# A change to a kernel

A Trainium2 kernel in raw Bass. Each change is traced through the code before it is run; then its result is given, and at the end why.

## The inputs

From the reference program:

~~~python
kernel_name = 'mk_decoder_postln_d2_seqx_r4_3f0a8c'
~~~

The reference program's inputs, by name, type and shape:

~~~text
x: float32 [8, 256, 512]
ctx_1024: float32 [8, 256, 256]
fside_BxSx2_0: float32 [8, 256, 2]
mask_BxS2_bf1: bool [8, 256]
L0_attn_Wq: float32 [2048, 512]
L0_attn_Wkv: float32 [256, 512]
L0_attn_Wkvh: float32 [32, 512]
L0_attn_Wg: float32 [32, 512]
L0_attn_Wout: float32 [512, 2048]
L0_xattn_Wq: float32 [512, 512]
L0_xattn_Wkv: float32 [256, 1024]
L0_xattn_Wout: float32 [512, 512]
L0_xattn_bout: float32 [512]
L0_ffn_gate_w: float32 [8, 512]
L0_ffn_w_up: float32 [1408, 512]
L0_ffn_w_gate: float32 [1408, 512]
L0_ffn_w_down: float32 [512, 1408]
L0_ffn_up_A: float32 [8, 16, 512]
L0_ffn_up_B: float32 [8, 1408, 16]
L0_ffn_gate_A: float32 [8, 16, 512]
L0_ffn_gate_B: float32 [8, 1408, 16]
L0_ffn_down_A: float32 [8, 16, 1408]
L0_ffn_down_B: float32 [8, 512, 16]
L1_attn_Wq: float32 [512, 512]
L1_attn_Wk: float32 [512, 128]
L1_attn_Wv: float32 [512, 128]
L1_attn_Wo: float32 [512, 512]
L1_attn_bo: float32 [512]
L1_xattn_Wq: float32 [512, 2048]
L1_xattn_Wk: float32 [256, 1024]
L1_xattn_Wv: float32 [256, 1024]
L1_xattn_Wo: float32 [2048, 512]
L1_ffn_w1: float32 [2048, 512]
L1_ffn_g1: float32 [512]
L1_ffn_w2: float32 [2048, 512]
L1_ffn_g2: float32 [512]
L1_ffn_w3: float32 [512, 2048]
L1_ffn_g3: float32 [2048]
~~~

## The kernel

This version passes the check below. Parts that the changes do not touch are left out, as marked.

~~~python
from contextlib import ExitStack
import numpy as np
import concourse.bass as bass
from concourse import mybir
F32 = mybir.dt.float32
F16 = mybir.dt.float16
BF16 = mybir.dt.bfloat16
U8 = mybir.dt.uint8
U32 = mybir.dt.uint32
ALU = mybir.AluOpType
ACT = mybir.ActivationFunctionType
X_AXIS = mybir.AxisListType.X
P = 128
B = 8
N = 256
NT = N // P
E = 512
KE = E // P
# ... lines 19 to 30 left out
class Steps:
    def __init__(self, eng, counter, b):
        self.eng, self.counter, self.b, self.n = eng, counter, b, 0
    def done(self, ins):
        ins.then_inc(self.counter.handle, 1)
        self.n += 1
        self.eng.wait_ge(*self.counter.count(self.b, self.n))
    def check(self):
        assert self.n == self.counter.per_seq, (self.n, self.counter.per_seq)
class Scope:
# ... lines 41 to 51 left out
    def sb(self, name, shape, dt):
        return self.stack.enter_context(self.nc.sbuf_tensor(f"{self.tag}_{name}", shape, dt))
    def counter(self, name, per_seq):
        self.counters.append(Counter(self.sem(name), per_seq))
        return self.counters[-1]
    def sem(self, name):
        self.sems.append(self.stack.enter_context(self.nc.semaphore(f"{self.tag}_{name}")))
        return self.sems[-1]
# ... lines 60 to 65 left out
def three(pe, out, a_hi, a_lo, b_hi, b_lo, first, last):
    pe.matmul(out, a_hi, b_hi, start=first, stop=False, skip_group_check=True)
    pe.matmul(out, a_hi, b_lo, start=False, stop=False, skip_group_check=True)
    return pe.matmul(out, a_lo, b_hi, start=False, stop=last, skip_group_check=True)
def load_and_split(nc, sc, G, pieces):
    flat = []
    for src, hi, lo in pieces:
# ... lines 73 to 76 left out
        for k0 in range(0, k, step):
            for c0 in range(0, n, width):
                at = (slice(None), slice(k0, min(k, k0 + step)), slice(c0, c0 + width))
                flat.append((src[at], hi[at], lo[at], p, at[1].stop - k0, width))
    NSTAGE = min(G.NSTAGE, len(flat))
    landed = [sc.sem(f"w_landed{i}") for i in range(NSTAGE)]
    hi_done, lo_done = sc.sem("w_hi"), sc.sem("w_lo")
    with nc.sbuf_tensor(f"{sc.tag}_stage", [P, NSTAGE, G.STAGE], F32) as stage, nc.Block() as block:
# ... lines 85 to 87 left out
        def _(sp):
            for i, (src, hi, lo, p, k, n) in enumerate(flat):
                if i >= NSTAGE:
                    sp.wait_ge(lo_done, i - NSTAGE + 1)
                sp.dma_start(staged(i, p, k, n), src).then_inc(landed[i % NSTAGE], 16)
        @block.scalar
        def _(act):
            for i, (src, hi, lo, p, k, n) in enumerate(flat):
                act.wait_ge(landed[i % NSTAGE], 16 * (i // NSTAGE + 1))
                act.copy(hi, staged(i, p, k, n)).then_inc(hi_done, 1)
        @block.vector
        def _(dve):
            for i, (src, hi, lo, p, k, n) in enumerate(flat):
                dve.wait_ge(hi_done, i + 1)
                dve.tensor_tensor(lo, staged(i, p, k, n), hi, ALU.subtract).then_inc(lo_done, 1)
# ... lines 103 to 123 left out
def x_low(dve, b, s, xT, banks):
    for n in range(NT):
        dve.wait_ge(*s.x_hi.count(b, n + 1))
        at = slice(n * P, (n + 1) * P)
        dve.tensor_tensor(xT[1][:, :, at], banks[n][:, :].rearrange("p (k t) -> p k t", k=KE), xT[0][:, :, at],
                          ALU.subtract).then_inc(s.x_lo.handle, 1)
# ... lines 130 to 149 left out
def normalize(dve, s, b, n, G):
    x_tile = G.x[:, bass.ds(b * NT + n, 1), :]
    dve.wait_ge(*s.rstd_ready.count(b, n + 1))
    dve.tensor_scalar(x_tile, G.r[:, n:n + 1, :], G.mv[:, n, 0:1], G.rstd[:, n:n + 1],
                      ALU.subtract, ALU.mult).then_inc(s.x_done.handle, 1)
# ... lines 155 to 163 left out
def attn0(nc, G, W):
    H, D = 16, 128
    QC = 4
    HC = H // QC
    NS = 2
    NPB = 3
    with Scope(nc, "a0") as sc:
# ... lines 171 to 199 left out
        prob = sc.sb("prob", [P, NPB, NT, N], F32)
# ... lines 201 to 203 left out
        pT = [sc.sb(f"pT{i}", [P, 2, NT, N], F16) for i in range(2)]
# ... lines 205 to 236 left out
        consts = sc.sem("consts")
        SB, Y = G.psS, G.psP
        sc.start_counters()
        with nc.Block() as block:
# ... lines 241 to 279 left out
            def _(pe):
# ... lines 281 to 286 left out
                for b in range(B):
# ... lines 288 to 331 left out
                    def scores(h):
                        if h >= NS:
                            pe.wait_ge(*s.e_ready.count(b, h - NS + 1))
                        S = SB[h % NS]
# ... lines 336 to 382 left out
            def _(act):
                x_high(act, 0, s, xT, G.psS)
                for b in range(B):
                    for n in range(NT):
                        act.wait_ge(*s.pr_ready.count(b, n + 1))
                        act.copy(v[0][:, n, :], G.psS[n][:, D:2 * D]).then_inc(s.v_hi.handle, 1)
# ... lines 389 to 408 left out
                    def expo(h):
                        act.wait_ge(*s.m_ready.count(b, h + 1))
                        if h >= NPB:
                            act.wait_ge(*s.t_ready.count(b, G_P + h - NPB + 1))
                        S, r = SB[h % NS], h % NPB
                        act.activation(prob[:, r, 0, 0:P], S[:, 0:P], ACT.Exp, bias=negmax[:, r, 0:1],
                                       accum_out=sums[:, r, 0:1])
                        act.activation(prob[:, r, 1, :], S[:, N:2 * N], ACT.Exp, bias=negmax[:, r, 1:2],
                                       accum_out=sums[:, r, 1:2]).then_inc(s.e_ready.handle, 1)
# ... lines 418 to 426 left out
                    def hi_o(h):
                        act.wait_ge(*s.o_ready.count(b, h + 1))
                        act.copy(oT[0][:, h, :], G.psO[h % 2][:, 0:N]).then_inc(s.o_hi.handle, 1)
# ... lines 430 to 438 left out
            def _(dve):
# ... lines 440 to 442 left out
                for b in range(B):
                    steps = Steps(dve, s.chain, b)
                    def lo(g, out_lo, out_hi, src):
                        dve.wait_ge(*s.t_hi.count(b, g + 1))
                        dve.tensor_tensor(out_lo, src, out_hi, ALU.subtract).then_inc(s.t_lo.handle, 1)
# ... lines 448 to 470 left out
                    def lo_q(j):
                        n, c = divmod(j, QC)
                        at = (slice(None), slice(c * HC, (c + 1) * HC), slice(n * P, (n + 1) * P))
# ... lines 474 to 498 left out
                    for j in range(8):
                        n, c = divmod(j, QC)
                        at = (slice(None), slice(c * HC, (c + 1) * HC), slice(n * P, (n + 1) * P))
                        lo(G_K + j, kT[1][at], kT[0][at], G.psT[j % 2][:, :].rearrange("p (k t) -> p k t", k=HC))
                    def rowmax(h):
                        S, r = SB[h % NS], h % NPB
                        dve.wait_ge(*s.s_ready.count(b, h + 1))
                        if h >= NPB:
                            dve.wait_ge(*s.e_ready.count(b, h - NPB + 1))
                        dve.tensor_reduce(negmax[:, r, 0:1], S[:, 0:P], X_AXIS, ALU.max, negate=True)
                        dve.tensor_reduce(negmax[:, r, 1:2], S[:, N:2 * N], X_AXIS, ALU.max, negate=True)\
                            .then_inc(s.m_ready.handle, 1)
# ... lines 511 to 539 left out
                    for n in range(NT):
                        normalize(dve, s, b, n, G)
                    steps.check()
# ... lines 543 to 554 stand in the diff
        @block.vector
        def _(dve):
            count = 0
            dve.wait_ge(landed, 16)
            for j in range(4):
                out = ang[:, 0, :, :].rearrange("p t (a j) -> p t a j", a=2)[:, :, :, j]
                last = dve.tensor_scalar(out, pos[:, :, :], float(np.float32(10000.0) ** np.float32(-j / 4)), None,
                                         ALU.mult)
            def then(ins):
                nonlocal count
                count += 1
                ins.then_inc(step, 1)
# ... lines 567 to 586 left out
        def _(act):
            act.wait_ge(step, 7)
            act.activation(trig[:, :, :, :], ang[:, :, :, :], ACT.Sin).then_inc(sin_done, 1)
def small_attention(nc, G, W, tag, H, D, KVH, causal, from_ctx, wq_dram, wkv_dram, wo_dram, bias_dram, at):
    GD = 4 * D
    HB = P // GD
    QB, KB = H // HB, KVH // HB
    KW = KVH * D
    VW = D + 1
# ... lines 596 to 602 stand in the diff
    SCALE = float(1.0 / np.sqrt(D))
    KSRC = KC if from_ctx else KE
    KH = H if HB > 1 else KVH
    with Scope(nc, tag) as sc:
        wq = [sc.sb(f"wq{i}", [P, KE, E], F16) for i in range(2)]
        wkv = [sc.sb(f"wkv{i}", [P, KSRC, 2 * KW], F16) for i in range(2)]
# ... lines 609 to 618 left out
        if from_ctx:
            xattn0_tables(nc, sc, G, W, rope)
        xT = [sc.sb(f"xT{i}", [P, KE, N], F16) for i in range(2)]
        oT = [sc.sb(f"oT{i}", [P, KE, N], F16) for i in range(2)]
        qS = sc.sb("qS", [P, 2, QB, N], F16)
# ... lines 624 to 632 stand in the diff
        SB, ST, OB, PB = G.psS, G.psT, G.psO, G.psP
        s = Names()
        s.bank_ready, s.bank_act, s.bank_dve = sc.sem("bank_ready"), sc.sem("bank_act"), sc.sem("bank_dve")
        s.hi_done, s.v_done = sc.sem("hi_done"), sc.sem("v_done")
        s.s_ready, s.m_done, s.slot_done = sc.sem("s_ready"), sc.sem("m_done"), sc.sem("slot_done")
# ... lines 638 to 646 stand in the diff
                   (("k", 0, KB), ("k", 1, KB), ("q", 0, QB), ("q", 1, QB)) for b0 in range(0, nb, 8)]
        assert len(sk_uses) == len(at["sk"])
        FIRST, LAST = -H, (B + 1) * H + 5
        def pieces_at(t):
            i, slot = divmod(t, H)
            out = []
            for kind, n in (("x", 0), ("x", 1), *kv_kinds, ("q", 0), ("q", 1)):
                if at[f"{kind}{n}"] == slot and 0 <= i + 1 < B:
                    out.append((kind, i + 1, n))
            for j, place in enumerate(at["sk"]):
                if place == slot and 0 <= i + 1 < B:
                    out.append(("sk", i + 1, j))
            for g in range(NG):
                b, rest = divmod(t - at["peak"] - g * GH, H)
                if rest == 0 and 0 <= b + 1 < B:
                    out.append(("peak", b + 1, g))
            for kind in ("o", "y"):
                for n in range(NT):
                    if at[f"{kind}{n}"] == slot and 0 <= i - 1 < B:
                        out.append((kind, i - 1, n))
            return out
# ... lines 668 to 674 stand in the diff
            for kind, b, n in pieces_at(t):
                who = frees_bank(kind, n)
# ... lines 677 to 683 stand in the diff
        def is_free(kind, b, n):
            return freed[use[kind, b, n]]
        def peak_head(t):
            b, h = divmod(t - at["S"], H)
            return (b + 1, h) if 0 <= b + 1 < B else None
# ... lines 689 to 694 stand in the diff
            return max(use["sk", b, j] for j, u in enumerate(sk_uses) if u[0] == kind)
        with nc.Block() as block:
            @block.sync
# ... lines 698 to 700 left out
                sp.wait_ge(s.landed, 16)
            @block.gpsimd
            def _(pool):
# ... lines 704 to 727 stand in the diff
                                pool.wait_ge(s.x_done, NT * (b - 1) + n + 1)
                            pool.tensor_tensor(G.r[:, n, :], G.x[:, b * NT + n, :], bias[:, :], ALU.add)\
                                .then_inc(s.r_biased, 1)
                    for kind, b, n in pieces_at(t - 3):
# ... lines 732 to 736 left out
            def _(pe):
                def project(b, kind, n):
# ... lines 739 to 741 left out
                    if kind in ("q", "kv"):
                        pe.wait_ge(*is_free("x", b, n))
# ... lines 744 to 754 left out
                                            G.x[:, b * NT + n, k * P:(k + 1) * P], G.ident[:, :])
                    last.then_inc(s.bank_ready, 1)
                def turn_stack(b, j):
# ... lines 758 to 763 stand in the diff
                    flat = st.rearrange("p h a d -> p (h a d)")
                    bank = bank_of("sk", b, j)[:, :].bitcast(F16)
                    for i in range(nb):
                        last = pe.transpose(bank[:, i * P:(i + 1) * P], flat[:, (b0 + i) * P:(b0 + i + 1) * P],
                                            G.ident_h[:, :])
                    last.then_inc(s.bank_ready, 1)
                def turn_peaks(b, g):
                    pe.wait_ge(s.slot_done, NG * b + g + 1)
                    bank = bank_of("peak", b, g)[:, :].bitcast(F16)
# ... lines 773 to 784 left out
                def output(b, n):
                    pe.wait_ge(*is_free("o", b, n))
# ... lines 787 to 793 left out
                def scores(b, h):
                    a = b * H + h
                    if h == 0:
                        for j in range(len(sk_uses)):
                            pe.wait_ge(*is_free("sk", b, j))
                    if a >= 2:
                        pe.wait_ge(s.m_done, a - 1)
                    S, first = SB[a % 2], 0
                    for n in range(NT):
                        w = (n + 1) * P if causal else N
                        last = pe.matmul(S[:, first:first + w], qS[:, b % 2, h // HB, n * P:(n + 1) * P],
                                         kS[:, b % 2, k_of(h), 0:w], start=True, stop=not causal,
                                         skip_group_check=True)
# ... lines 807 to 811 left out
                def scores_turned(b, h):
                    c = b * H + h
                    if h % GH == 0:
                        pe.wait_ge(*is_free("peak", b, h // GH))
                    if c >= 2:
                        pe.wait_ge(s.e_done, c - 1)
                    S = ST[c % 2]
                    for m in range(NT):
                        q0 = m * P if causal else 0
                        out = S[:, m * N:m * N + N - q0]
                        last = pe.matmul(out, kS[:, b % 2, k_of(h), m * P:(m + 1) * P], qS[:, b % 2, h // HB, q0:N],
                                         start=True, stop=not causal, skip_group_check=True)
                        if causal:
                            last = pe.matmul(S[:, m * N:m * N + P], G.causal[:, :], G.ident_b[:, :],
                                             start=False, stop=True, skip_group_check=True)
                    last.then_inc(s.st_ready, 1)
# ... lines 828 to 838 stand in the diff
                        out = OB[j % 2][:, (n * GH + h % GH) * VW:(n * GH + h % GH + 1) * VW]
# ... lines 840 to 849 stand in the diff
                    if 0 <= t < B * H:
                        scores_turned(*divmod(t, H))
                    if (found := pv_head(t)) is not None:
                        pv(*found)
                    for kind, b, n in pieces_at(t):
# ... lines 855 to 868 left out
            def move_stack(copy, b, j):
                kind, n, b0, nb = sk_uses[j]
                src = bank_of("sk", b, j)[:, :].bitcast(F16)[:, 0:nb * P].rearrange("p (k t) -> p k t", k=nb)
# ... lines 872 to 876 left out
                out = kS[:, b % 2, HB * b0:HB * (b0 + nb), rows].rearrange("p (j e) n -> p j e n", e=HB)
                copy(out[0:GD, :, 0, :], src[0:GD])
                return copy(out[GD:P, :, 1, :], src[GD:P])
            @block.scalar
            def _(act):
                def expo(b, h):
# ... lines 883 to 889 stand in the diff
                        act.wait_ge(s.bank_ready, use["peak", b - 2, NG - 1] + 1)
                def k_stack_is_free(b):
                    if b:
                        act.wait_ge(s.bank_ready, last_sk(b - 1, "k") + 1)
                def stack_hi(b, kind, n, src, scale):
                    heads = H if kind == "q" else KVH
                    out = q_stack[:, b % 2, n, :, 0:3:2, :] if kind == "q" else k_stack[:, n, :, 0:2, :]
                    view = src.rearrange("p (h d) -> p h d", d=D)
                    act.mul(out[:, :, 0, :], view, scale)
                    return act.mul(out[:, :, 1, :], view, scale)
# ... lines 900 to 910 stand in the diff
                        if kind in ("x", "o", "v", "kv", "peak") or turned_stack or (kind == "q" and not from_ctx):
                            bank = bank_of(kind, b, n)
                            act.wait_ge(s.bank_ready, use[kind, b, n] + 1)
                        if kind in ("x", "o"):
                            if kind == "x" and b:
                                act.wait_ge(s.bank_ready, use["q" if from_ctx else "kv", b - 1, NT - 1] + 1)
                                act.wait_ge(s.bank_ready, use["q", b - 1, NT - 1] + 1)
                            if kind == "o" and b:
                                act.wait_ge(s.bank_ready, use["y", b - 1, NT - 1] + 1)
                            hi = xT[0] if kind == "x" else oT[0]
# ... lines 921 to 927 stand in the diff
                            value(b, n, bank[:, KW:2 * KW]).then_inc(s.v_done, 1)
                        elif kind == "q" and not from_ctx:
                            q_stack_is_free(b)
                            stack_hi(b, "q", n, bank[:, :], SCALE).then_inc(s.hi_done, 1)
                        elif turned_stack:
                            if b >= 2:
                                act.wait_ge(s.st_ready, H * (b - 1))
                            move_stack(act.copy, b, n).then_inc(s.bank_act, 1)
                        elif kind == "peak":
# ... lines 937 to 943 stand in the diff
                            stack_hi(b, kind, n, part[:, unit(b, kind, n) % 2, 0, :], 1.0).then_inc(s.rot_hi, 1)
            @block.vector
            def _(dve):
                chained = [0]
                def step(ins):
                    chained[0] += 1
                    ins.then_inc(s.chain, 1)
                    dve.wait_ge(s.chain, chained[0])
                def rowmax(b, h):
                    a = b * H + h
                    dve.wait_ge(s.s_ready, a + 1)
                    S = SB[a % 2][:, 0:EW].rearrange("p (r m) -> p r m", r=PIECES)
                    dve.tensor_reduce(peak[:, h, :], S, X_AXIS, ALU.max).then_inc(s.m_done, 1)
                def fill_slots(b, g):
                    heads = slice(g * GH, (g + 1) * GH)
                    dve.wait_ge(s.m_done, b * H + (g + 1) * GH)
                    if causal:
                        step(dve.tensor_tensor(peak[:, heads, 1], peak[:, heads, 1], peak[:, heads, 2], ALU.max))
                    dve.tensor_scalar(q_stack[:, b % 2, :, heads, 3, 0], peak[:, heads, 0:NT].rearrange("p h n -> p n h"),
                                      -1.0 / SHIFT, None, ALU.mult).then_inc(s.slot_done, 1)
                def rotate_parts(b, kind, n):
# ... lines 965 to 967 left out
                    if u >= 2:
                        dve.wait_ge(s.stack_ready, u - 1)
# ... lines 970 to 974 left out
                    out = part[:, u % 2, 1, :].rearrange("p (h j e) -> p h j e", j=D // 2, e=2)
                    sin = tab[:, 1, :, :].rearrange("p a (j e) -> p a j e", e=2)
                    dve.tensor_tensor(out[:, :, :, 0], pairs[:, :, :, 1],
                                      sin[:, :, :, 0].broadcast_to([P, H, D // 2]), ALU.mult)
                    dve.tensor_tensor(out[:, :, :, 1], pairs[:, :, :, 0],
# ... lines 980 to 985 stand in the diff
                    rows = slice(n * P, (n + 1) * P)
                    if kind in ("x", "o"):
                        hi, lo = xT if kind == "x" else oT
                        ins = dve.tensor_tensor(lo[:, :, rows], bank[:, :].rearrange("p (k t) -> p k t", k=KE),
                                                hi[:, :, rows], ALU.subtract)
                    elif kind == "q":
                        st = q_stack[:, b % 2, n, :, :, :]
# ... lines 993 to 1000 stand in the diff
                def rows_of(b, g):
                    j = NG * b + g
                    dve.wait_ge(s.pv_done, b * H + (g + 1) * GH)
                    O = OB[j % 2][:, 0:NT * GH * VW].rearrange("p (n h d) -> p n h d", n=NT, h=GH)
                    if j:
                        dve.wait_ge(s.rows_done, j)
                    dve.reciprocal(inv[:, :, :], O[:, :, :, D]).then_inc(s.inv_ready, 1)
                    dve.wait_ge(s.inv_ready, j + 1)
                    if g == 0 and b:
                        dve.wait_ge(s.bank_ready, use["o", b - 1, NT - 1] + 1)
                    dve.tensor_tensor(o_rows[:, :, g * GH * D:(g + 1) * GH * D].rearrange("p n (h d) -> p n h d", d=D),
                                      O[:, :, :, 0:D], inv[:, :, :].rearrange("p n (h a) -> p n h a", a=1)
                                      .broadcast_to([P, NT, GH, D]), ALU.mult).then_inc(s.rows_done, 1)
                def measure(b, n):
# ... lines 1015 to 1018 left out
                    dve.wait_ge(*is_free("y", b, n))
# ... lines 1020 to 1023 left out
                def normalize(b, n):
                    dve.wait_ge(s.rstd_ready, NT * b + n + 1)
                    dve.tensor_scalar(G.x[:, b * NT + n, :], G.r[:, n, :], G.mv[:, n, 0:1], G.rstd[:, n:n + 1],
                                      ALU.subtract, ALU.mult).then_inc(s.x_done, 1)
                if HB > 1:
# ... lines 1029 to 1043 stand in the diff
                        elif kind == "sk" and n % 2 == 0:
                            dve.wait_ge(s.bank_ready, use[kind, b, n] + 1)
                            if b >= 2:
                                dve.wait_ge(s.st_ready, H * (b - 1))
# ... lines 1048 to 1053 stand in the diff
                        if kind == "y":
                            normalize(b, n)
# ... lines 1056 to 1068 stand in the diff
    NE, R = 8, 16
    NU = 4
    with Scope(nc, "f0") as sc:
        def pair(name, shape):
            return [sc.sb(f"{name}{i}", shape, F16) for i in range(2)]
# ... lines 1074 to 1145 left out
        consts = sc.sem("consts")
        sc.start_counters()
        with nc.Block() as block:
# ... lines 1149 to 1178 left out
            def _(pe):
                turn_x(pe, 0, s, G, xcur, G.psS)
                for b in range(B):
# ... lines 1182 to 1194 left out
                    for n in range(NT):
                        at = slice(n * P, (n + 1) * P)
# ... lines 1197 to 1226 left out
                    for i in range(TH_ + 3):
# ... lines 1228 to 1234 left out
                        if i == 1:
                            pe.wait_ge(*s.wts_ready.count(b, 1))
                            pe.matmul(G.psO[1][:, 0:NE], G.ident_h[:, :], G.ident_h[:, 0:NE], start=True, stop=True)
                            for j in range(2):
                                for part in range(2):
                                    last = pe.matmul(G.psO[1][:, j * N:(j + 1) * N], row_pick[:, j, :],
                                                     wts[part][:, :], start=part == 0, stop=part == 1,
                                                     skip_group_check=True)
# ... lines 1243 to 1252 left out
                        if i >= 3:
# ... lines 1254 to 1261 left out
                            for n in range(NT):
                                at = slice(n * P, (n + 1) * P)
# ... lines 1264 to 1267 left out
                    for n in range(NT):
                        at = slice(n * P, (n + 1) * P)
# ... lines 1270 to 1272 left out
            def _(act):
                x_high(act, 0, s, xT, G.psS)
                for b in range(B):
# ... lines 1276 to 1281 left out
                    for i in range(TH_ + 2):
# ... lines 1283 to 1297 left out
                        if i >= 2:
# ... lines 1299 to 1301 left out
                            act.copy(chs[0][:, t % 2, :, :], ch[:, t % 2, :, :]).then_inc(s.ch_hi.handle, 1)
                    x_high(act, b + 1, s, xT, G.psS)
            @block.vector
            def _(dve):
                dve.wait_ge(consts, 32)
                x_low(dve, 0, s, xT, G.psS)
                for b in range(B):
# ... lines 1309 to 1343 left out
                    for i in range(TH_ + 2):
# ... lines 1345 to 1354 left out
                        if i >= 2:
                            t = i - 2
                            dve.wait_ge(*s.ch_hi.count(b, t + 1))
                            dve.tensor_tensor(chs[1][:, t % 2, :, :], ch[:, t % 2, :, :], chs[0][:, t % 2, :, :],
                                              ALU.subtract).then_inc(s.ch_lo.handle, 1)
# ... lines 1360 to 1372 left out
def xattn1(nc, G, W):
    H, KVH, D = 16, 8, 128
    NS, NPB = 2, 3
    SCALE = float(1.0 / np.sqrt(np.float32(D)))
    with Scope(nc, "c1") as sc:
# ... lines 1378 to 1392 left out
        prob = sc.sb("prob", [P, NPB, NT, N], F32)
# ... lines 1394 to 1396 left out
        pT = pair("pT", [P, 2, NT, N])
# ... lines 1398 to 1403 left out
        NQ, NK, NV = H // 2, KVH // 2, NT * 2
# ... lines 1405 to 1425 left out
        landed, masks_ready = sc.sem("landed"), sc.sem("masks_ready")
        SB, Y = G.psS, G.psP
        PR = [G.psO[0], G.psO[1], G.psP[0], G.psP[1]]
        sc.start_counters()
        with nc.Block() as block:
# ... lines 1431 to 1453 left out
            def _(pe):
# ... lines 1455 to 1461 left out
                for b in range(B):
                    ctx_at = bass.ds(b * N, N)
                    for i in range(NPR):
# ... lines 1465 to 1475 left out
                        elif i < NK + NV:
                            n, cc = divmod(i - NK, 2)
                            at = bass.ds(b * N + n * P, P)
# ... lines 1479 to 1492 left out
                    def scores(h):
                        if h >= NS:
                            pe.wait_ge(*s.e_ready.count(b, h - NS + 1))
                        S, hk = SB[h % NS], h // 2
# ... lines 1497 to 1501 left out
                        pe.matmul(S[:, :].rearrange("p (n m) -> p n m", n=NT), ones_b[:, :], hidden, start=False,
                                  stop=True, skip_group_check=True).then_inc(s.s_ready.handle, 1)
# ... lines 1504 to 1539 left out
            def _(act):
                act.wait_ge(masks_ready, 4)
                x_high(act, 0, s, xT, G.psS)
                for b in range(B):
# ... lines 1544 to 1557 left out
                    def expo(h):
                        act.wait_ge(*s.m_ready.count(b, h + 1))
                        if h >= NPB:
                            act.wait_ge(*s.t_ready.count(b, h - NPB + 1))
                        S, r = SB[h % NS], h % NPB
                        for n in range(NT):
                            last = act.activation(prob[:, r, n, :], S[:, n * N:(n + 1) * N], ACT.Exp,
                                                  bias=negmax[:, r, n:n + 1], accum_out=sums[:, r, n:n + 1])
                        last.then_inc(s.e_ready.handle, 1)
# ... lines 1567 to 1572 left out
                    def hi_o(h):
                        act.wait_ge(*s.o_ready.count(b, h + 1))
                        act.copy(oT[0][:, h, :], G.psO[h % 2][:, 0:N]).then_inc(s.o_hi.handle, 1)
# ... lines 1576 to 1584 left out
            def _(dve):
# ... lines 1586 to 1595 left out
                for b in range(B):
                    steps = Steps(dve, s.chain, b)
                    dve.wait_ge(*s.seen_ready.count(b, 1))
                    for i in range(NPR):
# ... lines 1600 to 1602 left out
                        if i < NK:
                            at = (slice(None), slice(2 * i, 2 * i + 2), slice(None))
# ... lines 1605 to 1610 left out
                        else:
                            j = i - NK - NV
                            at = (slice(None), slice(2 * j, 2 * j + 2), slice(None))
                            last = dve.scalar_tensor_tensor(qT[1][at], two, SCALE, qT[0][at], ALU.mult, ALU.subtract)
                        last.then_inc(s.pr_lo.handle, 1)
                    def rowmax(h):
                        dve.wait_ge(*s.s_ready.count(b, h + 1))
                        if h >= NPB:
                            dve.wait_ge(*s.e_ready.count(b, h - NPB + 1))
                        dve.tensor_reduce(negmax[:, h % NPB, :], SB[h % NS][:, :].rearrange("p (n m) -> p n m", n=NT),
                                          X_AXIS, ALU.max, negate=True).then_inc(s.m_ready.handle, 1)
# ... lines 1622 to 1626 left out
                    def lo_p(h):
                        dve.wait_ge(*s.t_hi.count(b, h + 1))
                        dve.tensor_tensor(pT[1][:, h % 2, :, :], G.psT[h % 2][:, :].rearrange("p (m n) -> p m n", m=NT),
                                          pT[0][:, h % 2, :, :], ALU.subtract).then_inc(s.t_lo.handle, 1)
# ... lines 1631 to 1649 left out
def ternary_weights(nc, sc, G, drams, out, c127):
    WORDS = 8192
    with ExitStack() as stack:
        raw = stack.enter_context(nc.sbuf_tensor("f1_raw", [P, 3, WORDS], F32))
        def small(name, shape):
            return stack.enter_context(nc.sbuf_tensor(f"f1_{name}", shape, F32))
        part = small("part", [P, 3, 16])
# ... lines 1657 to 1660 left out
        sem = {k: sc.sem(k) for k in ("raw0", "raw1", "raw2", "w_step", "total_done", "logs_done", "signs_done", "abs_done")}
# ... lines 1662 to 1708 left out
def ffn1(nc, G, W):
# ... lines 1710 to 1713 left out
    with Scope(nc, "f1") as sc:
# ... lines 1715 to 1772 left out
        with nc.Block() as block:
# ... lines 1774 to 1788 left out
            def _(pool):
# ... lines 1790 to 1796 left out
                for b in range(B):
                    for j in range(NJ):
                        n, c = divmod(j, NCH)
                        pool.wait_ge(*s.h_ready.count(b, j + 1))
                        at = slice(c * E, (c + 1) * E)
# ... lines 1802 to 2006 left out
def build(nc, W, out, layers=6):
    with ExitStack() as stack:
        G = Names()
        G.STAGE, G.NSTAGE = 1024, 14
        def sb(name, shape, dt):
            return stack.enter_context(nc.sbuf_tensor(name, shape, dt))
# ... lines 2013 to 2026 left out
        bank = lambda name: stack.enter_context(nc.psum_tensor(name, [P, 512], F32))
# ... lines 2028 to 2069 left out
        ang = np.arange(N, dtype=np.float32)[:, None] * inv.astype(np.float32)[None, :]
# ... lines 2071 to 2083 left out
    for name, value in host.items():
        value = np.ascontiguousarray(value)
# ... lines 2086 to 2092 left out
~~~

## The check

Each version is built for the chip and then run in the instruction-level simulator with its race detector on. The run must end, and the outputs must be finite and agree with the reference within bounds. A version can fail by a data race, a semaphore race, a deadlock, NaN or inf, wrong values, a read of memory that it has not written, or a refusal by the build. The simulator fills memory that was never written with NaN and refuses most reads of bytes that still belong to an earlier tile.

## Change 1, to the kernel above

~~~diff
--- before.py
+++ after.py
@@ -543,12 +543,10 @@
 def xattn0_tables(nc, sc, G, W, rope):
     TWO_PI_HI, TWO_PI_LO = 6.28125, 2 * np.pi - 6.28125
     ROUND = float(1.5 * 2 ** 23)
-    pos = sc.sb("pos", [P, B * NT, 2], F32)
-    ang = sc.sb("ang", [P, 2, B * NT, 8], F32)
-    turns = sc.sb("turns", [P, 2, B * NT, 8], F32)
-    trig = sc.sb("trig", [P, 2, B * NT, 8], F32)
     landed, step, sin_done = sc.sem("pos_landed"), sc.sem("tab_step"), sc.sem("sin_done")
-    with nc.Block() as block:
+    with (nc.sbuf_tensor("c0_pos", [P, B * NT, 2], F32) as pos, nc.sbuf_tensor("c0_ang", [P, 2, B * NT, 8], F32) as ang,
+          nc.sbuf_tensor("c0_turns", [P, 2, B * NT, 8], F32) as turns,
+          nc.sbuf_tensor("c0_trig", [P, 2, B * NT, 8], F32) as trig, nc.Block() as block):
         @block.sync
         def _(sp):
             sp.dma_start(pos[:, :, :], W["fside"].rearrange("b (n p) a -> p (b n) a", p=P)).then_inc(landed, 16)
@@ -596,7 +594,7 @@
     NG = 4
     GH = H // NG
     GB = GH // HB
-    NPX = 5
+    NPX, NPH = 3, 6
     PIECES = 3 if causal else 2
     EW = 3 * P if causal else 2 * N
     SHIFT = 1024.0
@@ -624,9 +622,10 @@
         kS = sc.sb("kS", [P, 2, KH, N], F16)
         q_stack = sc.sb("q_stack", [P, 2, NT, H, 4, D], F16)
         k_stack = sc.sb("k_stack", [P, NT, KVH, 4, D], F16)
-        v_ones = sc.sb("v_ones", [P, 2, NT, KVH, VW], F32)
+        v_ones = [sc.sb(f"v_ones{i}", [P, 2, NT, KVH, VW], F16) for i in range(2)]
         part = sc.sb("part", [P, 2, 2, E], F32) if from_ctx else None
         prob = sc.sb("prob", [P, NPX, EW], F32)
+        pT = [sc.sb(f"pT{i}", [P, NPH, EW], F16) for i in range(2)]
         peak = sc.sb("peak", [P, H, PIECES], F32)
         inv = sc.sb("inv", [P, NT, GH], F32)
         o_rows = sc.sb("o_rows", [P, NT, E], F32)
@@ -638,9 +637,10 @@
         s.st_ready, s.e_done, s.pv_done, s.rows_done = (
             sc.sem("st_ready"), sc.sem("e_done"), sc.sem("pv_done"), sc.sem("rows_done"))
         s.rot_parts, s.rot_ready, s.rot_hi = sc.sem("rot_parts"), sc.sem("rot_ready"), sc.sem("rot_hi")
-        s.stack_ready, s.inv_ready = sc.sem("stack_ready"), sc.sem("inv_ready")
+        s.slot_clear, s.stack_ready, s.inv_ready = sc.sem("slot_clear"), sc.sem("stack_ready"), sc.sem("inv_ready")
         s.r_biased, s.chain, s.var_ready, s.rstd_ready, s.x_done = (
             sc.sem("r_biased"), sc.sem("chain"), sc.sem("var_ready"), sc.sem("rstd_ready"), sc.sem("x_done"))
+        s.p_hi_dve, s.p_hi_act, s.p_lo = sc.sem("p_hi_dve"), sc.sem("p_hi_act"), sc.sem("p_lo")
         s.zeroed, s.landed = sc.sem("zeroed"), sc.sem("bias_landed")
         kv_kinds = (("k", 0), ("k", 1), ("v", 0), ("v", 1)) if from_ctx else (("kv", 0), ("kv", 1))
         sk_uses = [(kind, n, b0, min(8, nb)) for kind, n, nb in
@@ -668,7 +668,7 @@
         def frees_bank(kind, n):
             if kind == "sk":
                 return "act" if n % 2 else "dve"
-            return "act" if kind in ("v", "peak") else "dve"
+            return "act" if kind == "peak" else "dve"
         use, freed, hi_at, v_at = {}, [], {}, {}
         freed_by = {"act": 0, "dve": 0}
         for t in range(FIRST, LAST):
@@ -677,7 +677,7 @@
                 freed_by[who] += 1
                 use[kind, b, n] = len(freed)
                 freed.append((s.bank_act if who == "act" else s.bank_dve, freed_by[who]))
-                if kind in ("x", "o", "kv") or (kind == "q" and not from_ctx):
+                if kind in ("x", "o", "v", "kv") or (kind == "q" and not from_ctx):
                     hi_at[kind, b, n] = len(hi_at) + 1
         def bank_of(kind, b, n):
             return PB[use[kind, b, n] % 2]
@@ -689,6 +689,13 @@
         def pv_head(t):
             b, h = divmod(t - at["PV"], H)
             return (b, h) if 0 <= b < B else None
+        def p_high(c):
+            return (s.p_hi_act if c % 2 else s.p_hi_dve), c // 2 + 1
+        def round_p(eng, copy, c):
+            eng.wait_ge(s.e_done, c + 1)
+            if c >= NPH:
+                eng.wait_ge(s.pv_done, c - NPH + 1)
+            copy(pT[0][:, c % NPH, :], prob[:, c % NPX, :]).then_inc(p_high(c)[0], 1)
         def unit(b, kind, n):
             return 4 * b + (0 if kind == "k" else 2) + n
         def last_sk(b, kind):
@@ -704,24 +711,37 @@
                 pool.memset(q_stack[:, :, :, :, 3, :], 0.0).then_inc(s.zeroed, 1)
                 pool.memset(k_stack[:, :, :, 3, 1:D], 0.0).then_inc(s.zeroed, 1)
                 pool.memset(k_stack[:, :, :, 3, 0:1], SHIFT).then_inc(s.zeroed, 1)
-                pool.memset(v_ones[:, :, :, :, D:VW], 1.0).then_inc(s.zeroed, 1)
-                def rotate(b, kind, n):
+                pool.memset(v_ones[0][:, :, :, :, D:VW], 1.0).then_inc(s.zeroed, 1)
+                pool.memset(v_ones[1][:, :, :, :, D:VW], 0.0).then_inc(s.zeroed, 1)
+                def add_parts(b, kind, n):
                     u = unit(b, kind, n)
                     pool.wait_ge(s.rot_parts, u + 1)
                     c, sn = part[:, u % 2, 0, :], part[:, u % 2, 1, :]
                     pool.tensor_tensor(c, c, sn, ALU.add).then_inc(s.rot_ready, 1)
+                def stack_lo(b, kind, n):
+                    u = unit(b, kind, n)
                     pool.wait_ge(s.rot_hi, u + 1)
                     out, hi = (q_stack[:, b % 2, n, :, 1, :], q_stack[:, b % 2, n, :, 0, :]) if kind == "q" else \
                         (k_stack[:, n, :, 2, :], k_stack[:, n, :, 0, :])
-                    pool.tensor_tensor(out, c.rearrange("p (h d) -> p h d", d=D), hi, ALU.subtract)
                     if kind == "q":
-                        pool.memset(q_stack[:, b % 2, n, :, 3, 0:1], 0.0)
-                    pool.drain().then_inc(s.stack_ready, 1)
+                        pool.memset(q_stack[:, b % 2, n, :, 3, 0:1], 0.0).then_inc(s.slot_clear, 1)
+                    pool.tensor_tensor(out, part[:, u % 2, 0, :].rearrange("p (h d) -> p h d", d=D), hi, ALU.subtract)\
+                        .then_inc(s.stack_ready, 1)
+                def low_p(c):
+                    pool.wait_ge(*p_high(c))
+                    pool.tensor_tensor(pT[1][:, c % NPH, :], prob[:, c % NPX, :], pT[0][:, c % NPH, :], ALU.subtract)\
+                        .then_inc(s.p_lo, 1)
                 pool.wait_ge(s.landed, 16)
                 for t in range(FIRST, LAST):
-                    for kind, b, n in pieces_at(t - 2):
-                        if from_ctx and kind in ("q", "k"):
-                            rotate(b, kind, n)
+                    if 0 <= t - 2 < B * H:
+                        low_p(t - 2)
+                    if from_ctx:
+                        for kind, b, n in pieces_at(t - 2):
+                            if kind in ("q", "k"):
+                                add_parts(b, kind, n)
+                        for kind, b, n in pieces_at(t - 4):
+                            if kind in ("q", "k"):
+                                stack_lo(b, kind, n)
                     for kind, b, n in pieces_at(t - 1):
                         if kind == "o":
                             if b:
@@ -758,6 +778,8 @@
                     kind, n, b0, nb = sk_uses[j]
                     if from_ctx:
                         pe.wait_ge(s.stack_ready, unit(b, kind, n) + 1)
+                        if kind == "q":
+                            pe.wait_ge(s.slot_clear, NT * b + n + 1)
                     else:
                         pe.wait_ge(*is_free("q" if kind == "q" else "kv", b, n))
                     st = q_stack[:, b % 2, n, :, :, :] if kind == "q" else k_stack[:, n, :, :, :]
@@ -828,11 +850,9 @@
                 def pv(b, h):
                     g, c = h // GH, b * H + h
                     j = NG * b + g
-                    pe.wait_ge(s.e_done, c + 1)
-                    if h == 0 and from_ctx:
-                        pe.wait_ge(*is_free("v", b, NT - 1))
-                    elif h == 0:
-                        pe.wait_ge(s.v_done, NT * (b + 1))
+                    pe.wait_ge(s.p_lo, c + 1)
+                    if h == 0:
+                        pe.wait_ge(*is_free("v" if from_ctx else "kv", b, NT - 1))
                     if h % GH == 0 and j >= 2:
                         pe.wait_ge(s.rows_done, j - 1)
                     for n in range(NT):
@@ -840,10 +860,12 @@
                         ms = range(n + 1 if causal else NT)
                         for m in ms:
                             q0 = m * N + n * P - (m * P if causal else 0)
-                            last = pe.matmul(out, prob[:, c % NPX, q0:q0 + P], v_ones[:, b % 2, m, h * KVH // H, :],
-                                             start=m == 0, stop=m == ms[-1], skip_group_check=True)
+                            hk = h * KVH // H
+                            last = three(pe, out, pT[0][:, c % NPH, q0:q0 + P], pT[1][:, c % NPH, q0:q0 + P],
+                                         v_ones[0][:, b % 2, m, hk, :], v_ones[1][:, b % 2, m, hk, :],
+                                         m == 0, m == ms[-1])
                     last.then_inc(s.pv_done, 1)
-                pe.wait_ge(s.zeroed, 6 if HB > 1 else 4)
+                pe.wait_ge(s.zeroed, 7 if HB > 1 else 5)
                 for t in range(FIRST, LAST):
                     if (found := peak_head(t)) is not None:
                         scores(*found)
@@ -883,7 +905,7 @@
                     c = b * H + h
                     act.wait_ge(s.st_ready, c + 1)
                     if c >= NPX:
-                        act.wait_ge(s.pv_done, c - NPX + 1)
+                        act.wait_ge(s.p_lo, c - NPX + 1)
                     act.activation(prob[:, c % NPX, :], ST[c % 2][:, 0:EW], ACT.Exp).then_inc(s.e_done, 1)
                 def q_stack_is_free(b):
                     if b >= 2:
@@ -900,11 +922,9 @@
                 def value(b, n, src):
                     if b >= 2:
                         act.wait_ge(s.pv_done, H * (b - 1))
-                    return act.copy(v_ones[:, b % 2, n, :, 0:D], src.rearrange("p (h d) -> p h d", d=D))
-                act.wait_ge(s.zeroed, 6 if HB > 1 else 4)
+                    return act.copy(v_ones[0][:, b % 2, n, :, 0:D], src.rearrange("p (h d) -> p h d", d=D))
+                act.wait_ge(s.zeroed, 7 if HB > 1 else 5)
                 for t in range(FIRST, LAST):
-                    if 0 <= t < B * H:
-                        expo(*divmod(t, H))
                     for kind, b, n in pieces_at(t - 1):
                         rows = slice(n * P, (n + 1) * P)
                         turned_stack = kind == "sk" and n % 2
@@ -921,7 +941,7 @@
                             act.copy(hi[:, :, rows], bank[:, :].rearrange("p (k t) -> p k t", k=KE))\
                                 .then_inc(s.hi_done, 1)
                         elif kind == "v":
-                            value(b, n, bank[:, 0:KW]).then_inc(s.bank_act, 1)
+                            value(b, n, bank[:, 0:KW]).then_inc(s.hi_done, 1)
                         elif kind == "kv":
                             k_stack_is_free(b)
                             stack_hi(b, "k", n, bank[:, 0:KW], 1.0).then_inc(s.hi_done, 1)
@@ -937,7 +957,11 @@
                             act.copy(qS[:, b % 2, GB * n:GB * (n + 1), :],
                                      bank[:, :].bitcast(F16).rearrange("p (i t) -> p i t", i=GB)[:, :, 0:N])\
                                 .then_inc(s.bank_act, 1)
-                    for kind, b, n in pieces_at(t - 2):
+                    if 0 <= t < B * H:
+                        expo(*divmod(t, H))
+                    if 0 <= t - 1 < B * H and (t - 1) % 2:
+                        round_p(act, act.copy, t - 1)
+                    for kind, b, n in pieces_at(t - 3):
                         if from_ctx and kind in ("q", "k"):
                             act.wait_ge(s.rot_ready, unit(b, kind, n) + 1)
                             (q_stack_is_free if kind == "q" else k_stack_is_free)(b)
@@ -980,6 +1004,10 @@
                                       sin[:, :, :, 1].broadcast_to([P, H, D // 2]), ALU.mult).then_inc(s.bank_dve, 1)
                     dve.wait_ge(*is_free(kind, b, n))
                     dve.memset(G.junk[:, :], 0.0).then_inc(s.rot_parts, 1)
+                def low_value(b, n, src):
+                    at = (slice(None), b % 2, n, slice(None), slice(0, D))
+                    return dve.tensor_tensor(v_ones[1][at], src.rearrange("p (h d) -> p h d", d=D), v_ones[0][at],
+                                             ALU.subtract)
                 def low(b, kind, n):
                     bank = bank_of(kind, b, n)
                     dve.wait_ge(s.hi_done, hi_at[kind, b, n])
@@ -993,8 +1021,11 @@
                         dve.memset(st[:, :, 3, 0:1], 0.0)
                         ins = dve.scalar_tensor_tensor(st[:, :, 1, :], bank[:, :].rearrange("p (h d) -> p h d", d=D),
                                                        SCALE, st[:, :, 0, :], ALU.mult, ALU.subtract)
+                    elif kind == "v":
+                        ins = low_value(b, n, bank[:, 0:KW])
                     else:
                         dve.wait_ge(s.v_done, NT * b + n + 1)
+                        low_value(b, n, bank[:, KW:2 * KW])
                         ins = dve.tensor_tensor(k_stack[:, n, :, 2, :], bank[:, 0:KW].rearrange("p (h d) -> p h d", d=D),
                                                 k_stack[:, n, :, 0, :], ALU.subtract)
                     ins.then_inc(s.bank_dve, 1)
@@ -1029,15 +1060,10 @@
                     halves = kS[:, :, :, :].rearrange("p c (j e) n -> p c j e n", e=HB)
                     dve.memset(halves[GD:P, :, :, 0, :], 0.0).then_inc(s.zeroed, 1)
                     dve.memset(halves[0:GD, :, :, 1, :], 0.0).then_inc(s.zeroed, 1)
-                dve.wait_ge(s.zeroed, 6 if HB > 1 else 4)
+                dve.wait_ge(s.zeroed, 7 if HB > 1 else 5)
                 for t in range(FIRST, LAST):
-                    if (found := peak_head(t)) is not None:
-                        b, h = found
-                        rowmax(b, h)
-                        if h % GH == GH - 1:
-                            fill_slots(b, h // GH)
                     for kind, b, n in pieces_at(t - 1):
-                        if kind in ("x", "o", "kv") or (kind == "q" and not from_ctx):
+                        if kind in ("x", "o", "v", "kv") or (kind == "q" and not from_ctx):
                             low(b, kind, n)
                         elif kind in ("q", "k"):
                             rotate_parts(b, kind, n)
@@ -1048,6 +1074,13 @@
                             move_stack(dve.tensor_copy, b, n).then_inc(s.bank_dve, 1)
                         elif kind == "y":
                             measure(b, n)
+                    if (found := peak_head(t)) is not None:
+                        b, h = found
+                        rowmax(b, h)
+                        if h % GH == GH - 1:
+                            fill_slots(b, h // GH)
+                    if 0 <= t - 1 < B * H and (t - 1) % 2 == 0:
+                        round_p(dve, dve.tensor_copy, t - 1)
                     if (found := pv_head(t - 1)) is not None and found[1] % GH == GH - 1:
                         rows_of(found[0], found[1] // GH)
                     for kind, b, n in pieces_at(t - 4):
@@ -1056,13 +1089,13 @@
 def xattn0(nc, G, W):
     small_attention(nc, G, W, "c0", 32, 16, 32, False, True, W["L0_xattn_Wq"], W["L0_xattn_Wkv"], W["L0_xattn_Wout"],
                     W["L0_xattn_bout"],
-                    {"k0": 0, "k1": 1, "x0": 2, "x1": 3, "q0": 4, "q1": 6, "o0": 7, "o1": 8, "y0": 10, "y1": 15,
-                     "v0": 17, "v1": 19, "sk": [7, 8, 9, 10, 12, 13, 14, 15], "S": 18, "peak": 27, "PV": 3})
+                    {"k0": 0, "k1": 1, "x0": 2, "x1": 4, "q0": 5, "q1": 7, "o0": 16, "o1": 17, "y0": 20, "y1": 22,
+                     "v0": 24, "v1": 26, "sk": [6, 8, 9, 10, 12, 13, 14, 15], "S": 18, "peak": 27, "PV": 5})
 def attn1(nc, G, W):
     small_attention(nc, G, W, "a1", 16, 32, 4, True, False, W["L1_attn_Wq"], W["L1_attn_Wkv"], W["L1_attn_Wo"],
                     W["L1_attn_bo"],
-                    {"x0": 0, "x1": 0, "kv0": 1, "kv1": 2, "q0": 3, "q1": 4, "o0": 7, "o1": 8, "y0": 11, "y1": 13,
-                     "sk": [3, 4, 5, 5, 6, 7], "S": 9, "peak": 14, "PV": 3})
+                    {"x0": 0, "x1": 0, "kv0": 2, "kv1": 3, "q0": 4, "q1": 5, "o0": 9, "o1": 10, "y0": 12, "y1": 13,
+                     "sk": [5, 6, 7, 7, 8, 8], "S": 10, "peak": 14, "PV": 5})
 def ffn0(nc, G, W):
     HID = 1408
     TH_ = HID // P
~~~

### Trace

1. The hunks, in order.
 - `xattn0_tables`: `pos`, `ang`, `turns`, `trig` move from the scope to a `with` around the Block.
 - Constants: `NPX` 5 to 3, new `NPH = 6`.
 - Buffers: `v_ones` becomes two F16 tensors; new `pT` pair, [P, 6, EW] F16.
 - Semaphores: `slot_clear`, `p_hi_dve`, `p_hi_act`, `p_lo`.
 - Bank tables: "v" is freed by DVE and joins `hi_at`.
 - Helpers `p_high`, `round_p`.
 - Pool: five memsets; `rotate` split into `add_parts` (t-2) and `stack_lo` (t-4), without the drain; `low_p` (t-2).
 - PE: `slot_clear` wait in `turn_stack`; `pv` through `three`; `zeroed` 5/7.
 - ACT: `expo` waits on `p_lo` and moves behind the pieces; odd `round_p`; rotated high parts at t-3.
 - DVE: `low_value`; rowmax moves behind the pieces; even `round_p`.
 - Slot tables of c0 and a1: `o`, `y`, `v`, `sk`, `S`, `PV` and others.

2. Tables. The four tensors hold 128 + 3·1024 = 3200 bytes per partition. The Block is the last item of the `with`, so it closes before the tensors do, and every user of them is inside it. `sc` still holds the semaphores. This closes.

3. Space. In c0, `prob` goes from 10240 to 6144 bytes, `pT` adds 2·6·512·2 = 12288, `v_ones` stays at 8704, and the tables return 3200: net +4992. In a1: 7680 to 4608, plus 9216, net +6144. `KC` and the globals are left out, so a total cannot be formed.

4. First writes. Does anything read `v_ones` columns D:VW before they are written? Pool sets [0] to 1.0 and [1] to 0.0 with one increment each; the memsets number 5, plus two on DVE when `HB > 1`. The waits `7 if HB > 1 else 5` match (c0: GD = 64, HB = 2; a1: GD = 128, HB = 1). Columns 0:D come from `value` and `low_value`. `pv` waits for `is_free("v" if from_ctx else "kv", b, NT - 1)`, a `bank_dve` count signalled by the DVE instruction in `low`. For "kv" that instruction follows `low_value` on VectorE, whose queue the Trainium skill gives as strict FIFO. Closed.

5. Reuse of `v_ones`. ACT waits `pv_done >= H * (b - 1)` before it writes the high part. DVE writes the low part only after `hi_done` (or `v_done`), so it inherits that order. Closed.

6. `prob` and `pT` rings. Head c: `expo(c)` at ACT t = c, `round_p(c)` at t = c+1 (even on DVE, odd on ACT), `low_p(c)` on Pool at t = c+2, `pv(c)` on PE at t = c+5. `expo(3)` waits `p_lo >= 1`, so `low_p(0)` has read `prob` slot 0, and it had waited for `round_p(0)`. `round_p(6)` waits `pv_done >= 1`, which frees `pT[0]` slot 0; `low_p(6)` follows it. Parity counts: c = 1 gives `p_hi_act` 1, c = 254 gives `p_hi_dve` 128, the 128th even head. Each semaphore has one incrementing engine. Closed.

7. Operands. Pool reads only SBUF (`prob`, `pT`, `part`, stacks), never PSUM. DVE's `low_value` reads one PSUM and one SBUF tensor. The matmuls are F16 on both sides. Closed.

8. The removed drain. The Trainium skill warns that consecutive Pool instructions do not order the cores. The slot memset now has its own `slot_clear`, and the subtraction has `stack_ready`. In c0, `turn_stack` waits for both when kind is "q". Units run k0, k1, q0, q1 at slots 0, 1, 5, 7, so counts 4b+1 to 4b+4 and NT·b+n+1 arrive in order. `part` slot u%2 is refilled only after `stack_ready >= u - 1`. Closed.

9. Bank order. `freed_by` counts in piece order; DVE and ACT take pieces in that same order at t-1, and `hi_done` likewise now that "v" signals it. Closed.

10. The slot tables, against waits that were not edited. `rows_of` holds, for g = 0 and b > 0, `dve.wait_ge(s.bank_ready, use["o", b - 1, NT - 1] + 1)`: `o_rows` must have been turned for the previous sequence. Does PE reach that turn in time with the new slots?
 In c0: H = 32, GH = 8, PV = 5. DVE calls it under `(found := pv_head(t - 1)) ... found[1] % GH == GH - 1`. For b = 1, h = 7: t - 1 - 5 = 39, so t = 45.
 The piece ("o", 0, 1) has `at["o1"] == 17` and `i - 1 == 0`, so it is issued by PE in iteration t = 32 + 17 = 49.
 Before the change: rows_of at 32 + 7 + 3 + 1 = 43, o1 at 40, so PE was ahead.

11. Can PE get to t = 49 while DVE stands in t = 45? PE runs `scores(*found)` at the head of each iteration, with `pe.wait_ge(s.m_done, a - 1)`. `S` is 18. At t = 48: divmod(30, 32) = (0, 30), so scores(1, 30), a = 62, and the wait is `m_done >= 61`. That needs rowmax of a = 60, which DVE does in the iteration t - 18 = 28, t = 46. DVE in t = 45 has done rowmax a = 59, count 60, and then stands in `rows_of`. So PE stops at the head of t = 48.

12. Can any other engine break this? `m_done` is incremented only by DVE's `rowmax`. `bank_ready` counts PE pieces in their fixed order; the awaited value includes the piece of t = 49, and PE's later pieces come after it. DVE's t = 46 is behind its own wait in program order. So DVE waits for PE's t = 49, PE for DVE's t = 46, on every schedule. If PE is held still earlier by a bank that DVE frees after t = 45, the cycle is the same.

13. Does DVE surely reach that wait? It comes after `pv_done >= 1*32 + 8`, which is pv(1, 7) on PE at t = 44, and after the reciprocal. PE reaches 44 with rowmax of t = 42 and earlier. The earlier g = 0 call, b = 0 at t = 13, skips the wait because `g == 0 and b` is false. So the stall falls at b = 1.

14. a1, for comparison: H = 16, GH = 4. rows_of(1, 0) at t = 16 + 3 + 5 + 1 = 25; ("o", 0, 1) at t = 16 + 10 = 26. PE at 26 needs rowmax of DVE's t = 24, done, and the bank of the second sk piece at t = 24, freed in the t = 25 piece loops before `rows_of`. That wait does not lock there. c0 alone carries the fault.

15. Weighing. Data order, counts and operands in the new split hold. Space cannot be summed; a refusal there would be the only thing met earlier, and the table tensors were released against it. The certain fault is the cycle in c0: `o1` moved to 17 while `rows_of` of group 0 falls at slot 13, and PE cannot run four iterations ahead of rowmax. The forecast is a deadlock in `xattn0` at the second sequence.

Verdict before the run: it deadlocks (chance of passing: 3 in 100).

### Result

The version deadlocked.

~~~text
DeadlockException: Deadlock detected!
simulate(): machine quiescent with 23 timeline(s) still parked — deadlock:
  core 0 I-11528: parked on SemWait { wait: SyncWait { sync_type: semaphore, id: 192, ant_name: Some("c0_p_hi_dve"), wait_mode: sem_ge_imm, wait_value: Some(24), wait_reg: None }, receive_overhead_ns: 35 }
  core 0 I-13520: parked on SemWait { wait: SyncWait { sync_type: semaphore, id: 175, ant_name: Some("c0_m_done"), wait_mode: sem_ge_imm, wait_value: Some(61), wait_reg: None }, receive_overhead_ns: 29 }
[cut]
~~~

## Trying a fix

Steps 10 to 12 found it: `c0_m_done` 61 is PE's scores(1, 30); `c0_p_hi_dve` 24 is Pool's low_p(46), awaiting DVE's t = 47. The message is cut. c0's `o` belongs in slots 6 to 12. Step 14 missed a1's peak at t = 26; kv1 behind kv0 locks likewise.

~~~diff
--- before.py
+++ after.py
@@ -1090,10 +1090,10 @@
     small_attention(nc, G, W, "c0", 32, 16, 32, False, True, W["L0_xattn_Wq"], W["L0_xattn_Wkv"], W["L0_xattn_Wout"],
                     W["L0_xattn_bout"],
-                    {"k0": 0, "k1": 1, "x0": 2, "x1": 4, "q0": 5, "q1": 7, "o0": 16, "o1": 17, "y0": 20, "y1": 22,
+                    {"k0": 0, "k1": 1, "x0": 2, "x1": 4, "q0": 5, "q1": 7, "o0": 8, "o1": 9, "y0": 20, "y1": 22,
                      "v0": 24, "v1": 26, "sk": [6, 8, 9, 10, 12, 13, 14, 15], "S": 18, "peak": 27, "PV": 5})
 def attn1(nc, G, W):
     small_attention(nc, G, W, "a1", 16, 32, 4, True, False, W["L1_attn_Wq"], W["L1_attn_Wkv"], W["L1_attn_Wo"],
                     W["L1_attn_bo"],
-                    {"x0": 0, "x1": 0, "kv0": 2, "kv1": 3, "q0": 4, "q1": 5, "o0": 9, "o1": 10, "y0": 12, "y1": 13,
+                    {"x0": 0, "x1": 0, "kv0": 3, "kv1": 4, "q0": 4, "q1": 5, "o0": 9, "o1": 9, "y0": 12, "y1": 13,
                      "sk": [5, 6, 7, 7, 8, 8], "S": 10, "peak": 14, "PV": 5})
 def ffn0(nc, G, W):
~~~

c0's `o` turns fall at 40 and 41, after rows_of at 37, before 45. In a1, o1 at 25 no longer needs o0's bank behind the peak; kv at 3 and 4 meets `pv_done` from slot 4 without kv1 needing kv0's bank. Every bank then comes from a piece one slot earlier or more. Counts and space stay. The bank wait itself is likely, being left out; a fault hidden in a1 is the main risk. Chance of passing: 77 in 100.

The patched version passed the check.

The pass confirms that both tables run clear of a lock; no chip ran it. It does not prove that the a1 edits were needed, since the c0 edit was not run without them: "locks likewise" rests on bank waits guessed from left-out lines. The patch cures c0's cycle. "slots 6 to 12" is a safe choice, not a proven bound. Given up is the spacing: c0's slots 8 and 9 and a1's 4 and 9 now hold two bank pieces.

## Why change 1 failed

The rule comes from the code: a wait must not need its partner further ahead than the waiter's own signals let the partner run. Here `m_done >= a - 1` lets PE run only about two iterations past DVE's rowmax. Before the change, `"o1": 8` put the turn at t = 40, three iterations ahead of `rows_of` at 43. A chip would hang too: the waits are unsatisfiable on any schedule, and the Trainium skill's page on debugging hangs names that as a cause.

The trace in hindsight. Steps 10 to 12 decided it, and they hold.

Step 14 has the iterations right but names the wrong bank, "the bank of the second sk piece at t = 24", so "That wait does not lock there" and "c0 alone carries the fault" do not follow and are likely false. For a1, t = 26 also holds the peak piece g = 3 (26 - 14 - 12 = 0), placed before o1. The uses run sk, sk, o0, peak, o1, so o1 takes o0's bank, which DVE frees in its t = 26, after `rows_of` in t = 25. Given the bank wait, whose lines are left out, a1 likely locks too. The kv pieces likely lock it sooner: at b = 2 the uses run kv0 and peak (t = 18), then kv1 (t = 19), so kv1 takes kv0's bank. DVE frees that bank only after ACT's `value`, which waits for `pv_done >= 16`, and that is PE's pv(0, 15) at t = 20. No run had the cured c0 table with a1's table of change 1. The patched version has both a1 turns at t = 25. The run reached c0, which settles step 3's space doubt for building.

To carry over. When a slot table of a software pipeline is changed, recompute for each wait between engines, those across sequences included, the iteration of the waiter and of the awaited piece, then check which ring or bank stops the producer before it, counting every piece that takes a bank in between.
